# A change to a kernel

A Trainium2 kernel in raw Bass. Each change is traced through the code before it is run; then its result is given, and at the end why.

## The inputs

The reference program's inputs, by name, type and shape:

~~~text
L0_attn_x: float32 [1, 2048, 256]
L0_attn_Wq: float32 [256, 256]
L0_attn_bq: float32 [256]
L0_attn_Wk: float32 [256, 64]
L0_attn_bk: float32 [64]
L0_attn_Wv: float32 [256, 64]
L0_attn_bv: float32 [64]
L0_attn_Wo: float32 [256, 256]
L0_attn_bo: float32 [256]
L0_ffn_gate_w: float32 [64, 256]
L0_ffn_experts_w1: float32 [64, 176, 256]
L0_ffn_experts_w2: float32 [64, 256, 176]
L0_ffn_shared_gate_up: float32 [704, 256]
L0_ffn_shared_down: float32 [256, 352]
~~~

## The kernel

This version passes the check below. Parts that the changes do not touch are left out, as marked.

~~~python
import concourse.bass as bass
from concourse import mybir
from contextlib import ExitStack
import numpy as np
T, H = 2048, 256
NH, NKV, HD = 16, 4, 16
E, I, K = 64, 176, 6
SI = 2 * I
P = 128
NT = T // P
QB = 512
NB = T // QB
J = NH // NKV
HI = I // 2
CH = H // P
UNITS = NB * NKV
MROWS = 3
NBLK = 160
SLOTS = NBLK * P
STEP = 8
ROWS = T * K
RW = H + 1
EPS = 1e-5
BIG = -1.0e30
def preln_attention_moe(nc, x, w_qkv, b_q, b_k, b_v, b_o, w_o, gate, w_sh1, w_sh2, w1, w2, trig, cst, out):
    f32, bf16, i32, u32 = mybir.dt.float32, mybir.dt.bfloat16, mybir.dt.int32, mybir.dt.uint32
    ALU, ACT, AX = mybir.AluOpType, mybir.ActivationFunctionType, mybir.AxisListType
    ds = bass.ds
    xs_d = nc.dram_tensor("slot_rows", [SLOTS, RW], f32).ap()
    y_d = nc.dram_tensor("expert_rows", [ROWS, H], f32).ap()
    ctx = ExitStack()
    with ctx:
        def sb(name, shape, dt=f32):
            return ctx.enter_context(nc.sbuf_tensor(name, shape, dt))
        def sem(name):
            return ctx.enter_context(nc.semaphore(name))
        x_sb = sb("x_sb", [P, NT * H])
        wqkv = sb("wqkv", [P, CH, 384])
        bq, bk = sb("bq", [P, 2]), sb("bk", [32, 2])
        bv, bo = sb("bv", [P, NKV * HD]), sb("bo", [P, H])
        wo = sb("wo", [P, NKV, H])
        gate_sb = sb("gate_sb", [P, CH, E])
        sh1 = sb("sh1", [P, CH, 2 * SI])
        sh2 = sb("sh2", [HI, 4, H])
        c_sb = sb("c_sb", [P, cst.shape[1]])
        ident = c_sb[:, 0:128]
        qmask = c_sb[:, 128:640]
        kmask = c_sb[:, 640:768]
        iota_e = c_sb[:, 768:832]
        tri_before = c_sb[0:E, 832:896]
        tri_upto = c_sb[0:E, 896:960]
        blk_start = c_sb[0:E, 960:960 + NBLK]
        ones_col = c_sb[0:E, 1120:1121]
        ident16 = sb("ident16", [P, P], bf16)
        kmask16 = sb("kmask16", [P, P], bf16)
        stats = sb("stats", [P, NT, 6])
        mv = sb("mv", [P, NT * 2])
        rstd = sb("rstd", [P, NT])
        rs_tmp = sb("rs_tmp", [P, 2, NT])
        xn = sb("xn", [P, 4, H])
        xnT = sb("xnT", [P, CH, QB])
        q_aug = sb("q_aug", [P, UNITS, QB], bf16)
        k_pad = sb("k_pad", [P, J, NKV * T], bf16)
        v_all = sb("v_all", [P, NKV * NT * 32])
        v_cur = sb("v_cur", [P, NT, 32])
# ... lines 66 to 68 left out
        rot = o_nrm[:, 2 * T:4 * T].bitcast(bf16).rearrange("p (a t) -> p a t", a=4)
# ... lines 70 to 72 left out
        m_stage = sb("m_stage", [P, 4, P], bf16)
# ... lines 74 to 78 left out
        places = {"k_pad": [k_pad[:, :, :].rearrange("p a b -> p (a b)").bitcast(f32), 0, J * NKV * T // 2],
                  "o_nrm": [o_nrm[:, :], 0, UNITS * QB],
                  "p_ring": [p_ring[:, :, :].rearrange("p a b -> p (a b)"), 0, 8 * QB],
                  "q_aug": [q_aug[:, :, :].rearrange("p a b -> p (a b)").bitcast(f32), 0, UNITS * QB // 2]}
        def lt(n, dt=f32, rows=P, where="k_pad"):
            ap, at, size = places[where]
            places[where][1] += n
            assert at + n <= size, where
            return ap[0:rows, at:at + n] if dt == f32 else ap[0:rows, at:at + n].bitcast(dt)
# ... lines 88 to 115 left out
        bank = [ctx.enter_context(nc.psum_tensor(f"bank{n}", [P, 512], f32)) for n in range(8)]
        bank16 = [b[:, :].bitcast(bf16) for b in bank]
        S_Q = bank[0:4]
        S_K = bank[4:6]
        PV = bank[6]
        passed = sem("passed")
        ld_x = [sem(f"ld_x{n}") for n in range(4)]
        (ld_w, ld_c, ld_late, consts16, q_zeroed, k_zeroed, v_ones, dve, pool) = map(sem, (
            "ld_w", "ld_c", "ld_late", "consts16", "q_zeroed", "k_zeroed", "v_ones", "dve_chain", "pool_chain"))
        (xn_ready, xn_used, xnT_ready, q_mm, k_mm, v_mm, rot_terms, rot_done, qk_placed, v_done) = map(sem, (
            "xn_ready", "xn_used", "xnT_ready", "q_mm", "k_mm", "v_mm", "rot_terms", "rot_done",
            "qk_placed", "v_done"))
        (sq_ready, sq_used, sk_ready, p_ready, pv_done, v_staged, max_ready, split_done, mT_ready, mT_copied,
         mrow_placed, o_done, pv_copied, sums_moved, inverted, inv_moved, scale_ready,
         scale_row_set, xb_done) = map(sem, (
            "sq_ready", "sq_used", "sk_ready", "p_ready", "pv_done", "v_staged", "max_ready", "split_done",
            "mT_ready", "mT_copied", "mrow_placed", "o_done", "pv_copied", "sums_moved", "inverted",
            "inv_moved", "scale_ready", "scale_row_set", "xb_done"))
        (wo_mm, x1_done, xn2_ready, xn2_used, xn2T_ready, logit_mm, logit_sub,
         exp_done, chosen_ready) = map(sem, (
# ... lines 136 to 150 left out
        out_stored = [sem(f"out_stored{n}") for n in range(4)]
        def wait(eng, s, value):
            if not isinstance(value, int) or value > 0:
                eng.wait_ge(s, value)
        def wait_apart(eng, s, value):
            wait(eng, s, value)
            if not isinstance(value, int):
                eng.sem_inc(passed, 1)
        class Chain:
            def __init__(self, eng, s):
                self.eng, self.s, self.base, self.n = eng, s, 0, 0
            def link(self, ins):
                self.n += 1
                ins.then_inc(self.s, 1)
                wait_apart(self.eng, self.s, self.base + self.n)
            def enter(self, step, per):
                self.start, self.per = self.base + self.n, per
                self.base, self.n = step * per + self.start, 0
            def leave(self, steps):
                assert self.n == self.per
                self.base, self.n = self.start + steps * self.per, 0
        def key_tiles(b):
            return 4 * (b + 1)
        def tiles_before(b, g):
            return g * key_tiles(b) + 8 * b * (b + 1)
        def maxes_before(b, g):
            return g * (16 * (b + 1)) + 32 * b * (b + 1)
        def max_chunks(b):
            return [(tt, c, j) for tt in range(4) for c in range(b + 1) for j in range(J)]
        def bodies(eng, body):
            for g in range(2):
                body(0, g, 0, g + 2)
            for b in range(NB):
                if b:
                    with eng.Fori(0, 2) as g:
                        body(b, g, b, g + 2)
                if b + 1 < NB:
                    with eng.Fori(0, 2) as g:
                        body(b, g + 2, b + 1, g)
            for g in range(2):
                body(NB - 1, g + 2, None, g)
        def has_next(mb, mg):
            return mb is not None or mg == 0
        block = ctx.enter_context(nc.Block())
        @block.sync
        def _(sp):
            xt = x.rearrange("o (n p) h -> p (o n) h", p=P)
            xv = x_sb[:, :].rearrange("p (n h) -> p n h", h=H)
            sp.dma_start(xv[:, 0:4, :], xt[:, 0:4, :]).then_inc(ld_x[0], 16)
            sp.dma_start(c_sb[:, :], cst).then_inc(ld_c, 16)
            for n in range(1, 4):
                sp.dma_start(xv[:, 4 * n:4 * n + 4, :], xt[:, 4 * n:4 * n + 4, :]).then_inc(ld_x[n], 16)
            sp.dma_start(wqkv[:, :, :], w_qkv).then_inc(ld_w, 16)
            sp.dma_start(bq[:, :], b_q).then_inc(ld_w, 16)
            sp.dma_start(bk[:, :], b_k).then_inc(ld_w, 16)
            sp.dma_start(bv[:, :], b_v).then_inc(ld_w, 16)
            sp.dma_start(bo[:, :], b_o).then_inc(ld_w, 16)
            sp.dma_start(o_nrm[:, 0:2 * T], trig).then_inc(ld_w, 16)
            sp.dma_start(wo[:, :, :], w_o).then_inc(ld_late, 16)
            sp.dma_start(gate_sb[:, :, :], gate).then_inc(ld_late, 16)
            sp.dma_start(sh1[:, :, :], w_sh1).then_inc(ld_late, 16)
            sp.dma_start(sh2[:, :, :], w_sh2).then_inc(ld_late, 16)
            sp.wait_ge(q_zeroed, 1)
            sp.wait_ge(k_zeroed, 1)
            sp.wait_ge(rot_done, 4 * NB + 4)
            q_rows = q_aug[:, :, :].rearrange("p (b g) t -> p b g t", b=NB)
            for g in range(NKV):
                for j in range(J):
                    for part in range(2):
                        row = 32 * j + MROWS + 8 * part
                        src = 32 * j + 8 * g
                        sp.dma_start(q_rows[row:row + 8, :, g, :],
                                     rot[src:src + 8, part, :].rearrange("p (b t) -> p b t", b=NB)).then_inc(qk_placed, 16)
                        sp.dma_start(k_pad[row:row + 8, j, g * T:(g + 1) * T],
                                     rot[8 * g:8 * g + 8, 2 + part, :]).then_inc(qk_placed, 16)
            def place_max_rows(u):
                wait_apart(sp, mT_copied, u + 1)
                for j in range(J):
                    rows = slice(32 * j, 32 * j + MROWS)
                    sp.dma_start(q_aug[rows, ds(u, 1), :], m_T[rows, :].unsqueeze(1)).then_inc(mrow_placed, 16)
            def move_sums(u):
                wait_apart(sp, pv_copied, u + 1)
                wait(sp, inverted, u)
                for j in range(J):
                    sp.dma_start(sums[32 * j:32 * j + 32, :],
                                 heads[32 * j + HD:32 * j + HD + 1, :].rearrange("p (r c) -> p r c", c=16)).then_inc(sums_moved, 16)
                wait_apart(sp, inverted, u + 1)
                wait(sp, scale_ready, u)
                for j in range(J):
                    sp.dma_start(scale_row[32 * j:32 * j + 1, :].rearrange("p (r c) -> p r c", c=16),
                                 inv_sums[32 * j:32 * j + 32, :]).then_inc(inv_moved, 16)
            def body(b, g, mb, mg):
                if not (isinstance(g, int) and b + g == 0):
                    move_sums(g + (4 * b - 1))
                if has_next(mb, mg):
                    place_max_rows(g + (4 * b + 1))
# ... lines 247 to 251 left out
            def load_weights(it, s):
                expert = sp.value_load(eob[0:1, ds(it * STEP + s, 1)], min_val=0, max_val=E - 1)
                sp.wait_ge(down_mm, it * STEP + (s + 1))
                sp.dma_start(w1s[s % 4].unsqueeze(1), w1[:, ds(expert, 1), :, :]).then_inc(w_loaded[s % 4], 16)
                sp.dma_start(w2s[s % 4].unsqueeze(1), w2[:, ds(expert, 1), :, :]).then_inc(w_loaded[s % 4], 16)
            with sp.Fori(0, NBLK // STEP) as it:
                for s in range(STEP):
# ... lines 259 to 261 left out
            y_t = y_d.rearrange("(n p k) h -> p n (k h)", p=P, k=K)
            with sp.Fori(0, NT // 4) as it:
                for h in range(4):
                    sp.wait_ge(summed, it * 4 + (h + 1))
                    sp.dma_start(yk[h].unsqueeze(1), y_t[:, ds(it * 4 + h, 1), :]).then_inc(yk_loaded[h], 16)
        @block.gpsimd
        def _(gp):
            chain = Chain(gp, pool)
            chain.link(nc.gpsimd.memset(k_pad[:, :, :].rearrange("p a b -> p (a b)").bitcast(f32), 0.0))
            for j in range(J):
                chain.link(nc.gpsimd.memset(k_pad[32 * j:32 * j + MROWS, j, :], 1.0))
            gp.sem_inc(k_zeroed, 1)
            nc.gpsimd.memset(m_stage[:, :, :], 0.0)
            nc.gpsimd.memset(v_all[:, :], 16.0).then_inc(v_ones, 1)
            gp.sem_inc(rot_done, 4)
            with gp.Fori(0, NB) as b:
                for n, op in enumerate((ALU.subtract, ALU.add, ALU.subtract, ALU.add)):
                    rows = P if n < 2 else 32
                    gp.wait_ge(rot_terms, b * 8 + (2 * n + 2))
                    nc.gpsimd.tensor_tensor(rot[0:rows, n, ds(b * QB, QB)], p_ring[0:rows, 2 * n, :],
                                            p_ring[0:rows, 2 * n + 1, :], op).then_inc(rot_done, 1)
            def stage_v(b, g):
                nst, before = key_tiles(b), tiles_before(b, g)
                for st in range(nst):
                    wait_apart(gp, pv_done, before + (4 - nst + st + 1) if st < nst - 4 else before)
                    nc.gpsimd.tensor_copy(v_cur[:, st, :], v_all[:, ds(g * (NT * 32) + st * 32, 32)]).then_inc(v_staged, 1)
            def split(u):
                part = [m_stage[:, :, :].rearrange("p t (j r) -> p t j r", j=J)[:, :, :, r] for r in range(MROWS)]
                neg, r1, r2 = (t[:, :].rearrange("p (t j) -> p t j", t=4) for t in (m_neg, m_r1, m_r2))
                gp.wait_ge(max_ready, u + 1)
                wait_apart(gp, mT_ready, u)
                chain.link(nc.gpsimd.tensor_scalar(m_neg[:, :], m_row[:, :], -1.0, None, ALU.mult))
                chain.link(nc.gpsimd.tensor_copy(part[0], neg))
                chain.link(nc.gpsimd.tensor_tensor(r1, neg, part[0], ALU.subtract))
                chain.link(nc.gpsimd.tensor_copy(part[1], r1))
                chain.link(nc.gpsimd.tensor_tensor(r2, r1, part[1], ALU.subtract))
                nc.gpsimd.tensor_copy(part[2], r2).then_inc(split_done, 1)
            def normalise(u):
                gp.wait_ge(scale_ready, u + 1)
                nc.gpsimd.tensor_tensor(o_nrm[:, ds(u * QB, QB)], heads, scale, ALU.mult).then_inc(o_done, 1)
            def body(b, g, mb, mg):
                stage_v(b, g)
                if has_next(mb, mg):
                    chain.base, chain.n = g * 5 + (split_links + 5 * (4 * b + 1)), 0
                    split(g + (4 * b + 1))
                if not (isinstance(g, int) and b + g == 0):
                    normalise(g + (4 * b - 1))
            gp.wait_ge(v_done, NB + 1)
            split_links = chain.n
            split(0)
            bodies(gp, body)
            normalise(UNITS - 1)
            chain.base, chain.n = split_links + 5 * UNITS, 0
            gp.wait_ge(xn_ready, NT)
            for n in range(NT):
                nc.gpsimd.tensor_tensor(x_sb[:, n * H:(n + 1) * H], x_sb[:, n * H:(n + 1) * H], bo[:, :], ALU.add
                                        ).then_inc(xb_done, 1)
            gp.wait_ge(pv_done, tiles_before(NB - 1, NKV))
            nc.gpsimd.memset(ones_row, 1.0)
            nc.gpsimd.iota(row_i.rearrange("p (n k) -> p n k", k=K), [[P * K, NT], [1, K]], base=0, channel_multiplier=K
                           ).then_inc(late_consts, 1)
            gp.wait_ge(late_consts, 1)
            nc.gpsimd.tensor_copy(row_f, row_i).then_inc(late_consts, 1)
            gp.wait_ge(filled, 16 * UNITS)
            gp.wait_ge(slot_ready, 1)
            for n in range(NT):
                gp.wait_ge(staged, n + 1)
                for k in range(K):
                    at = n * K + k
                    gp.indirect_dma_start(
                        out=xs_d[:, :], out_offset=bass.IndirectOffsetOnAxis(ap=slot_i.bitcast(u32)[:, at:at + 1], axis=0),
                        in_=stage[n % 2][:, k, :], in_offset=None).then_inc(scattered[n % 2], 16)
            def scatter(it, s):
                gp.wait_ge(idy_ready, it * STEP + (s + 1 + STEP))
                wait_apart(gp, y_ready, it * STEP + (s + 3))
                gp.indirect_dma_start(
                    out=y_d[:, :], out_offset=bass.IndirectOffsetOnAxis(ap=ids_y[s].bitcast(u32), axis=0),
                    in_=ys[s], in_offset=None, bounds_check=ROWS - 1, oob_is_err=False).then_inc(y_stored[s], 16)
            with gp.Fori(0, NBLK // STEP) as it:
                for s in range(STEP):
                    scatter(it, s)
        @block.scalar
        def _(act):
            act.sem_inc(xnT_ready, 2)
            with act.Fori(0, NB) as b:
                act.wait_ge(xn_used, b * 4 + 8)
                act.wait_ge(v_mm, b + 1)
                for c in range(CH):
                    nc.scalar.copy(xnT[:, c, :], bank[c][:, :]).then_inc(xnT_ready, 1)
            def copy_max_rows(u):
                act.wait_ge(mT_ready, u + 1)
                wait(act, mrow_placed, u * (16 * J))
                nc.scalar.copy(m_T[:, :], bank16[7][:, 0:QB]).then_inc(mT_copied, 1)
            xs_fill = xs_d.rearrange("(b p) w -> p b w", p=P)
            act.wait_ge(fill_set, 1)
            def body(b, g, mb, mg):
                before = tiles_before(b, g)
                act.dma_start(xs_fill[:, ds((g + 4 * b) * (NBLK // UNITS), NBLK // UNITS), :],
                              fill.unsqueeze(1).to_broadcast([P, NBLK // UNITS, RW])).then_inc(filled, 16)
                for st in range(key_tiles(b)):
                    if st == key_tiles(b) - 1 and has_next(mb, mg):
                        copy_max_rows(g + (4 * b + 1))
                    at = 128 * max(0, st - 4 * b)
                    for j in range(J):
                        chunk = 4 * st + j
                        act.wait_ge(sk_ready, before * 4 + (chunk + 1))
                        if j == 0:
                            wait(act, pv_done, before + (st - 1))
                        nc.scalar.activation(p_ring[:, chunk % 8, at:QB], S_K[j % 2][:, at:QB], ACT.Exp).then_inc(p_ready, 1)
                act.wait_ge(pv_done, before + key_tiles(b))
                wait(act, o_done, g + 4 * b)
                nc.scalar.copy(heads, PV[:, :]).then_inc(pv_copied, 1)
            copy_max_rows(0)
            bodies(act, body)
            for b in range(NB):
                act.wait_ge(xn2_used, b + 1)
                for c in range(CH):
                    nc.scalar.copy(xn2T[:, c, b * QB:(b + 1) * QB], bank[2 + 2 * (b % 2) + c][:, :]).then_inc(xn2T_ready, 1)
            for h in range(2):
                act.wait_ge(logit_sub, h + 1)
# ... lines 382 to 386 left out
            def stage_tile(b, m):
                if isinstance(b, int):
                    wait(act, scattered[m % 2], m // 2 * (16 * K))
                else:
                    act.wait_ge(scattered[m % 2], b * (32 * K) + m // 2 * (16 * K))
                nc.scalar.copy(stage[m % 2][:, :, 0:H], xn2_all[:, ds(b * (4 * H) + m * H, H)].unsqueeze(1).to_broadcast([P, K, H]))
                nc.scalar.copy(stage[m % 2][:, :, H], row_f[:, ds(b * (4 * K) + m * K, K)]).then_inc(staged, 1)
            act.wait_ge(slot_ready, 1)
            act.wait_ge(xn2_ready, NT)
            act.wait_ge(late_consts, 2)
            def gates_and_tiles(b):
                for m in range(4):
                    act.wait_ge(sh_mm, b * 4 + (m + 1))
                    act.wait_ge(hs_ready, b * 4 + (m + 1))
                    nc.scalar.activation(sg[:, m % 2, :], bank[m % 2][0:HI, :], ACT.Silu).then_inc(sg_ready, 1)
                    stage_tile(b, m)
# ... lines 403 to 408 left out
            def load_rows(it, s):
                act.wait_ge(idy_ready, it * STEP + (s + 1))
                act.dma_start(xg[s].unsqueeze(1), xs_v[:, ds(it * STEP + s, 1), :]).then_inc(xg_loaded[s], 16)
            def silu(it, s):
                act.wait_ge(up_mm, it * STEP + (s + 3))
                act.wait_ge(down_mm, it * STEP + (s + 3))
                nc.scalar.activation(hT[s % 2], bank[2 + s % 2][0:HI, 0:2 * P], ACT.Silu).then_inc(h_ready, 1)
            def copy_y(it, s):
                act.wait_ge(down_mm, it * STEP + (s + 5))
                wait(act, y_stored[s], it * 16)
                nc.scalar.copy(ys[s], bank[4 + s % 2][:, 0:H]).then_inc(y_ready, 1)
            act.sem_inc(h_ready, 2)
            act.sem_inc(y_ready, 2)
# ... lines 422 to 424 left out
            def silu_and_copy(it):
                for s in range(STEP):
                    silu(it + (s + 1) // STEP, (s + 1) % STEP)
                    load_rows(it + (s + 6) // STEP, (s + 6) % STEP)
                    copy_y(it, s)
# ... lines 430 to 441 left out
            with act.Fori(0, NT // 4) as it:
                for h in range(4):
                    act.wait_ge(summed, it * 4 + (h + 5))
                    act.dma_start(out_t[:, ds(it * 4 + h, 1), :], acc[h].unsqueeze(1)).then_inc(out_stored[h], 16)
            for h in range(4):
                act.wait_ge(out_stored[h], 16 * (NT // 4) + 16)
        @block.vector
        def _(v):
            chain = Chain(v, dve)
            link = chain.link
            nc.vector.memset(q_aug[:, :, :].rearrange("p a b -> p (a b)").bitcast(f32), 0.0).then_inc(q_zeroed, 1)
            v.wait_ge(ld_c, 16)
            nc.vector.tensor_copy(ident16[:, :], ident)
            nc.vector.tensor_copy(kmask16[:, :], kmask).then_inc(consts16, 1)
            def inv_sqrt(n, at=0):
                var, y, y2, half = mv_all[:, at:at + n, 1], rstd[:, at:at + n], rs_tmp[:, 0, 0:n], rs_tmp[:, 1, 0:n]
                link(nc.vector.tensor_scalar(half, var, EPS, None, ALU.add))
                link(nc.vector.tensor_scalar(y2.bitcast(i32), half.bitcast(i32), 1, None, ALU.logical_shift_right))
                nc.vector.tensor_scalar(half, half, 0.5, None, ALU.mult)
                link(nc.vector.tensor_scalar(y.bitcast(i32), y2.bitcast(i32), -1.0, float(0x5F3759DF), ALU.mult, ALU.add))
                for _ in range(3):
                    link(nc.vector.scalar_tensor_tensor(y2, y, -1.0, y, ALU.mult, ALU.mult))
                    link(nc.vector.tensor_tensor(y2, y2, half, ALU.mult))
                    link(nc.vector.scalar_tensor_tensor(y, y2, 1.5, y, ALU.add, ALU.mult))
            mv_all = mv[:, :].rearrange("p (n w) -> p n w", w=2)
            for n in range(NT):
                if n % 4 == 0:
                    v.wait_ge(ld_x[n // 4], 16)
                last = nc.vector.bn_stats(stats[:, n, :], x_sb[:, n * H:(n + 1) * H])
            link(last)
            for n in range(NT):
                last = nc.vector.bn_aggr(mv[:, 2 * n:2 * n + 2], stats[:, n, :])
            link(last)
            inv_sqrt(NT)
            v.wait_ge(ld_w, 16 * 6)
            v.wait_ge(v_ones, 1)
            v_rows = v_all[:, :].rearrange("p (g m) -> p g m", g=NKV)
            v.sem_inc(v_done, 1)
            with v.Fori(0, NB) as b:
                v.wait_ge(xn_used, b * 4 + 4)
                for tt in range(4):
                    nc.vector.tensor_scalar(xn[:, tt, :], x_sb[:, ds(b * (4 * H) + tt * H, H)], mv[:, ds(b * 8 + 2 * tt, 1)],
                                            rstd[:, ds(b * 4 + tt, 1)], ALU.subtract, ALU.mult).then_inc(xn_ready, 1)
                v.wait_ge(rot_done, b * 4 + 4)
                for part, (mm, bias, rows) in enumerate(((q_mm, bq, P), (k_mm, bk, 32))):
                    even, odd = bank[2 + 2 * part][0:rows, :], bank[3 + 2 * part][0:rows, :]
                    v.wait_ge(mm, b + 1)
                    for n, (src, w, tabl) in enumerate(((even, 0, cos), (odd, 1, sin), (even, 0, sin), (odd, 1, cos))):
                        nc.vector.scalar_tensor_tensor(p_ring[0:rows, 4 * part + n, :], src, bias[0:rows, w:w + 1],
                                                       tabl[0:rows, ds(b * QB, QB)], ALU.add, ALU.mult).then_inc(rot_terms, 1)
                v.wait_ge(v_mm, b + 2)
                v_ps = bank[6][:, 0:4 * NKV * HD].rearrange("p (n g d) -> p n g d", n=4, g=NKV)
                bv_g = bv[:, :].rearrange("p (g d) -> p g d", g=NKV)
                for tt in range(4):
                    last = nc.vector.tensor_tensor(v_rows[:, :, ds(b * 128 + tt * 32, HD)], v_ps[:, tt, :, :], bv_g, ALU.add)
                last.then_inc(v_done, 1)
            nc.vector.memset(scale_row, 1.0).then_inc(scale_row_set, 1)
            v.wait_ge(xn_used, NT + 4)
            nc.vector.memset(fill, float(ROWS)).then_inc(fill_set, 1)
            def row_max(b, g, n):
                tt, c, j = max_chunks(b)[n]
                src = S_Q[n % 4]
                at = m_part[:, tt * J + j, c:c + 1]
                (v.wait_ge if c < b else lambda *a: wait_apart(v, *a))(sq_ready, maxes_before(b, g) + (n + 1))
                if c < b:
                    nc.vector.reduce_max(at, src[:, :], AX.X).then_inc(sq_used, 1)
                else:
                    w = 128 * (tt + 1)
                    nc.vector.tensor_tensor_reduce(out=src[:, 0:w], in0=src[:, 0:w], in1=qmask[:, 512 - w:512], scale=1.0,
                                                   scalar=-3.0e38, op0=ALU.add, op1=ALU.max, accum_out=at).then_inc(sq_used, 1)
            def row_max_all(b, g, u, between=None):
                wait_apart(v, max_ready, u)
                for n in range(16 * (b + 1)):
                    row_max(b, g, n)
                    if between:
                        between(n + 1)
                v.wait_ge(sq_used, maxes_before(b, g) + 16 * (b + 1))
                wait(v, split_done, u)
                nc.vector.reduce_max(m_row[:, :], m_part[:, :, 0:b + 1], AX.X).then_inc(max_ready, 1)
            def invert_sums(u):
                v.wait_ge(sums_moved, (u + 1) * (16 * J))
                nc.vector.reciprocal(inv_sums[:, :], sums[:, :]).then_inc(inverted, 1)
            def spread_scale(u):
                v.wait_ge(inv_moved, (u + 1) * (16 * J))
                wait_apart(v, o_done, u)
                nc.vector.stream_shuffle(scale, scale_row, [0] * 32).then_inc(scale_ready, 1)
            def body(b, g, mb, mg):
                def between(n):
                    if n == 8:
                        invert_sums(g + (4 * b - 1))
                    if n == 16:
                        spread_scale(g + (4 * b - 1))
                if isinstance(g, int) and b + g == 0:
                    between = None
                if mb is not None:
                    row_max_all(mb, mg, g + (4 * b + 2), between)
                else:
                    between(8)
                    between(16)
# ... lines 541 to 544 left out
            spread_scale(UNITS - 1)
            v.wait_ge(xb_done, NT)
            for h in range(2):
                tiles = range(8 * h, 8 * h + 8)
                for n in tiles:
                    xs = x_sb[:, n * H:(n + 1) * H]
                    v.wait_ge(wo_mm, n + 1)
                    nc.vector.tensor_tensor(xs, bank[n % 2][:, 0:H], xs, ALU.add).then_inc(x1_done, 1)
                v.wait_ge(x1_done, 8 * h + 8)
                for n in tiles:
# ... lines 555 to 563 left out
            def each(t):
                return t.rearrange("p (n e) -> p n e", n=8)
# ... lines 566 to 607 left out
            link(nc.vector.tensor_scalar(cnt[:, 3:4], bank[5][0:E, 0:1], -1.0, None, ALU.add))
            nc.vector.tensor_scalar(past_end, blk_start, cnt[:, 4:5], None, ALU.is_ge).then_inc(past_ready, 1)
            nc.vector.tensor_scalar(cum, cum, cnt[:, 3:4], None, ALU.add).then_inc(slotT_ready, 1)
            for n in range(2):
                v.wait_ge(slotT_mm, n + 1)
# ... lines 613 to 626 left out
            with v.Fori(0, NB) as b:
# ... lines 628 to 631 left out
                for tt in range(4):
                    xs = x_sb[:, ds(b * (4 * H) + tt * H, H)]
                    v.wait_ge(shd_mm, b * 4 + (tt + 5))
                    nc.vector.tensor_tensor(xs, bank[4 + tt % 2][:, 0:H], xs, ALU.add).then_inc(sh_added, 1)
            def rows_T(it, s):
                v.wait_ge(xg_T, it * STEP + (s + 5))
                v.wait_ge(up_mm, it * STEP + (s + 1))
                nc.vector.tensor_copy(xgT[s % 2], bank[s % 2][:, 0:H]).then_inc(xgT_ready, 1)
                wait(v, y_stored[s], it * 16)
                nc.vector.tensor_copy(ids_y[s], xg[s][:, H:RW]).then_inc(idy_ready, 1)
            v.sem_inc(xgT_ready, 2)
            v.sem_inc(idy_ready, STEP)
            def blocks(it):
                for s in range(STEP):
                    rows_T(it, s)
# ... lines 647 to 652 left out
            with v.Fori(0, NT // 4) as it:
                chain.enter(it, 4 * (K - 1))
                for h in range(4):
                    v.wait_ge(yk_loaded[h], it * 16 + 16)
                    v.wait_ge(out_stored[h], it * 16 + 16)
                    for k in range(K):
# ... lines 659 to 663 left out
                        else:
                            ins.then_inc(summed, 1)
                chain.leave(NT // 4)
        @block.tensor
        def _(pe):
            def mm(o, lhsT, rhs, first=True, last=True):
                return nc.tensor.matmul(o, lhsT, rhs, start=first, stop=last)
            pe.wait_ge(ld_c, 16)
            pe.wait_ge(ld_w, 16 * 6)
            pe.sem_inc(xn_used, 4)
            pe.sem_inc(v_mm, 1)
            with pe.Fori(0, NB) as b:
                pe.wait_ge(xnT_ready, b * 2 + 2)
                for tt in range(4):
                    pe.wait_ge(xn_ready, b * 4 + (tt + 1))
                    for c in range(CH):
                        last = nc.tensor.transpose(bank[c][:, tt * P:(tt + 1) * P], xn[:, tt, c * P:(c + 1) * P], ident)
                    last.then_inc(xn_used, 1)
                pe.wait_ge(xnT_ready, b * 2 + 4)
                pe.wait_ge(v_done, b + 1)
                cols = ((2, 0, P, q_mm), (3, P, P, q_mm), (4, 2 * P, 32, k_mm), (5, 2 * P + 32, 32, k_mm))
                for n, (bk_n, at, m, done) in enumerate(cols):
                    for c in range(CH):
                        last = mm(bank[bk_n][0:m, :], wqkv[:, c, at:at + m], xnT[:, c, :], c == 0, c == CH - 1)
                    if n % 2:
                        last.then_inc(done, 1)
                for tt in range(4):
                    for c in range(CH):
                        last = mm(bank[6][:, tt * 64:(tt + 1) * 64], xnT[:, c, tt * P:(tt + 1) * P],
                                  wqkv[:, c, 320:384], c == 0, c == CH - 1)
                last.then_inc(v_mm, 1)
            def score_q(b, g, n):
                tt, c, j = max_chunks(b)[n]
                w = QB if c < b else 128 * (tt + 1)
                before = maxes_before(b, g)
                wait(pe, sq_used, before + (n - 3))
                mm(S_Q[n % 4][:, 0:w], q_aug[:, ds(g + 4 * b, 1), tt * P:(tt + 1) * P].rearrange("p u t -> p (u t)"),
                   k_pad[:, j, ds(g * T + c * QB, w)]).then_inc(sq_ready, 1)
            def score_k(b, g, st, j):
                n, before = 4 * st + j, tiles_before(b, g)
                at = 128 * max(0, st - 4 * b)
                diagonal = st >= 4 * b
                wait(pe, p_ready, before * 4 + (n - 1))
                o = S_K[j % 2]
                last = mm(o[:, at:QB], k_pad[:, j, ds(g * T + st * P, P)],
                          q_aug[:, ds(g + 4 * b, 1), at:QB].rearrange("p u t -> p (u t)"), True, not diagonal)
                if diagonal:
                    last = mm(o[:, at:at + P], ident16[:, :], kmask16[:, :], False, True)
                last.then_inc(sk_ready, 1)
            def p_times_v(b, g, st):
                before = tiles_before(b, g)
                at = 128 * max(0, st - 4 * b)
                pe.wait_ge(p_ready, before * 4 + (4 * st + 4))
                pe.wait_ge(v_staged, before + (st + 1))
                if st == 0:
                    wait(pe, pv_copied, g + 4 * b)
                for j in range(J):
                    last = mm(PV[32 * j:32 * j + 32, at:QB], v_cur[:, st, :], p_ring[:, (4 * st + j) % 8, at:QB],
                              st == 0, st == key_tiles(b) - 1)
                last.then_inc(pv_done, 1)
            def transpose_max(u):
                pe.wait_ge(split_done, u + 1)
                wait(pe, mT_copied, u)
                for tt in range(4):
                    last = nc.tensor.transpose(bank16[7][:, tt * P:(tt + 1) * P], m_stage[:, tt, :], ident16[:, :])
                last.then_inc(mT_ready, 1)
            def body(b, g, mb, mg):
                nst = key_tiles(b)
                n_max = 16 * (mb + 1) if mb is not None else 0
                pe.wait_ge(mrow_placed, g * (16 * J) + (4 * b + 1) * 16 * J)
                for st in range(nst):
                    if st == nst - 2 and has_next(mb, mg):
                        transpose_max(g + (4 * b + 1))
                    todo = list(range(n_max * st // nst, n_max * (st + 1) // nst))
                    for j in range(J):
                        for n in todo[len(todo) * j // J:len(todo) * (j + 1) // J]:
                            score_q(mb, mg, n)
                        score_k(b, g, st, j)
                    if st:
                        p_times_v(b, g, st - 1)
                p_times_v(b, g, nst - 1)
            pe.wait_ge(consts16, 1)
            pe.wait_ge(qk_placed, 16 * 4 * NKV * J)
            for g in range(2):
                for n in range(16):
                    score_q(0, g, n)
            transpose_max(0)
            bodies(pe, body)
            pe.wait_ge(ld_late, 16 * 4)
            pe.wait_ge(o_done, UNITS)
            for n in range(NT):
                wait(pe, x1_done, n - 1)
                for g in range(NKV):
                    at = (n // 4 * NKV + g) * QB + n % 4 * P
                    last = mm(bank[n % 2][:, 0:H], o_nrm[:, at:at + P], wo[:, g, :], g == 0, g == NKV - 1)
                last.then_inc(wo_mm, 1)
            def xn2_to_T(b):
                wait(pe, xn2T_ready, 2 * (b - 1))
                for n in range(4 * b, 4 * b + 4):
                    pe.wait_ge(xn2_ready, n + 1)
                    for c in range(CH):
                        last = nc.tensor.transpose(bank[2 + 2 * (b % 2) + c][:, n % 4 * P:(n % 4 + 1) * P],
                                                   xn2_all[:, n * H + c * P:n * H + (c + 1) * P], ident)
                last.then_inc(xn2_used, 1)
# ... lines 768 to 809 left out
            def rows_T(it, s):
                pe.wait_ge(xg_loaded[s], it * 16 + 16)
                pe.wait_ge(xgT_ready, it * STEP + (s + 1))
                for c in range(CH):
                    last = nc.tensor.transpose(bank[s % 2][:, c * P:(c + 1) * P], xg[s][:, c * P:(c + 1) * P], ident)
                last.then_inc(xg_T, 1)
            def up(it, s):
                pe.wait_ge(w_loaded[s % 4], it * (STEP // 4 * 32) + (s // 4 * 32 + 32))
                pe.wait_ge(xgT_ready, it * STEP + (s + 3))
                pe.wait_ge(h_ready, it * STEP + (s + 1))
                for i in range(2):
                    for c in range(CH):
                        last = mm(bank[2 + s % 2][0:HI, i * P:(i + 1) * P], w1s[s % 4][:, c, i * HI:(i + 1) * HI],
                                  xgT[s % 2][:, c * P:(c + 1) * P], c == 0, c == CH - 1)
                last.then_inc(up_mm, 1)
            def down(it, s):
                pe.wait_ge(h_ready, it * STEP + (s + 3))
                pe.wait_ge(y_ready, it * STEP + (s + 1))
                for i in range(2):
                    last = mm(bank[4 + s % 2][:, 0:H], hT[s % 2][:, i * P:(i + 1) * P], w2s[s % 4][:, i, :], i == 0, i == 1)
                last.then_inc(down_mm, 1)
# ... lines 831 to 849 left out
_INS = ["x", "w_qkv", "b_q", "b_k", "b_v", "b_o", "w_o", "gate", "w_sh1", "w_sh2", "w1", "w2", "trig", "cst"]
def constants():
    freqs = (np.float32(10000.0) ** -(np.arange(0, H, 2, dtype=np.float32) / np.float32(H)))[:HD // 2]
    ang = np.outer(freqs, np.arange(T, dtype=np.float32)).astype(np.float32)
    rows = np.tile(ang.astype(np.float64), (P // (HD // 2), 1))
# ... lines 855 to 866 left out
def laid_out(a):
    def chunks(w, rows):
        return w.reshape(-1, rows, w.shape[-1]).transpose(1, 0, 2)
    def q_cols(w):
        w = w.reshape(-1, NKV, J, HD // 2, 2).transpose(0, 2, 1, 3, 4)
        return [w[..., n].reshape(w.shape[0], -1) for n in range(2)]
    def k_cols(w):
        w = w.reshape(-1, NKV, HD // 2, 2)
        return [w[..., n].reshape(w.shape[0], -1) for n in range(2)]
# ... lines 876 to 898 left out
def kernel(**inputs):
    import concourse.bacc as _bacc
    from concourse.bass_utils import run_bass_kernel_spmd as _run
    arrays = {f"in_{k}": np.ascontiguousarray(v) for k, v in laid_out({k: np.asarray(v) for k, v in inputs.items()}).items()}
    nc = _bacc.Bacc("TRN2", target_bir_lowering=False, num_devices=1)
    args = [nc.dram_tensor(f"in_{n}", arrays[f"in_{n}"].shape, mybir.dt.from_np(arrays[f"in_{n}"].dtype),
                           kind="ExternalInput").ap() for n in _INS]
    out = nc.dram_tensor("out", (1, T, H), mybir.dt.float32, kind="ExternalOutput").ap()
    preln_attention_moe(nc, *args, out)
    r = _run(nc, [arrays], core_ids=[0])
    return r.results[0]["out"]
~~~

## The check

Each version is built for the chip and then run in the instruction-level simulator with its race detector on. The run must end, and the outputs must be finite and agree with the reference within bounds. A version can fail by a data race, a semaphore race, a deadlock, NaN or inf, wrong values, a read of memory that it has not written, or a refusal by the build. The simulator fills memory that was never written with NaN and refuses most reads of bytes that still belong to an earlier tile.

## Change 1, to the kernel above

~~~diff
--- before.py
+++ after.py
@@ -26,6 +26,8 @@
     f32, bf16, i32, u32 = mybir.dt.float32, mybir.dt.bfloat16, mybir.dt.int32, mybir.dt.uint32
     ALU, ACT, AX = mybir.AluOpType, mybir.ActivationFunctionType, mybir.AxisListType
     ds = bass.ds
+    q_d = nc.dram_tensor("rotated_q", [NB, J, NKV, HD, QB], bf16).ap()
+    k_d = nc.dram_tensor("rotated_k", [NB, NKV, HD, QB], bf16).ap()
     xs_d = nc.dram_tensor("slot_rows", [SLOTS, RW], f32).ap()
     y_d = nc.dram_tensor("expert_rows", [ROWS, H], f32).ap()
     ctx = ExitStack()
@@ -51,6 +53,7 @@
         tri_upto = c_sb[0:E, 896:960]
         blk_start = c_sb[0:E, 960:960 + NBLK]
         ones_col = c_sb[0:E, 1120:1121]
+        zero = sb("zero", [P, 1])
         ident16 = sb("ident16", [P, P], bf16)
         kmask16 = sb("kmask16", [P, P], bf16)
         stats = sb("stats", [P, NT, 6])
@@ -120,8 +123,8 @@
         PV = bank[6]
         passed = sem("passed")
         ld_x = [sem(f"ld_x{n}") for n in range(4)]
-        (ld_w, ld_c, ld_late, consts16, q_zeroed, k_zeroed, v_ones, dve, pool) = map(sem, (
-            "ld_w", "ld_c", "ld_late", "consts16", "q_zeroed", "k_zeroed", "v_ones", "dve_chain", "pool_chain"))
+        (ld_w, ld_qkv, k_ones, rot_stored, zero_set, ld_c, ld_late, consts16, q_zeroed, k_zeroed, v_ones, dve, pool) = map(sem, (
+            "ld_w", "ld_qkv", "k_ones", "rot_stored", "zero_set", "ld_c", "ld_late", "consts16", "q_zeroed", "k_zeroed", "v_ones", "dve_chain", "pool_chain"))
         (xn_ready, xn_used, xnT_ready, q_mm, k_mm, v_mm, rot_terms, rot_done, qk_placed, v_done) = map(sem, (
             "xn_ready", "xn_used", "xnT_ready", "q_mm", "k_mm", "v_mm", "rot_terms", "rot_done",
             "qk_placed", "v_done"))
@@ -198,9 +201,9 @@
             xv = x_sb[:, :].rearrange("p (n h) -> p n h", h=H)
             sp.dma_start(xv[:, 0:4, :], xt[:, 0:4, :]).then_inc(ld_x[0], 16)
             sp.dma_start(c_sb[:, :], cst).then_inc(ld_c, 16)
+            sp.dma_start(wqkv[:, :, :], w_qkv).then_inc(ld_qkv, 16)
             for n in range(1, 4):
                 sp.dma_start(xv[:, 4 * n:4 * n + 4, :], xt[:, 4 * n:4 * n + 4, :]).then_inc(ld_x[n], 16)
-            sp.dma_start(wqkv[:, :, :], w_qkv).then_inc(ld_w, 16)
             sp.dma_start(bq[:, :], b_q).then_inc(ld_w, 16)
             sp.dma_start(bk[:, :], b_k).then_inc(ld_w, 16)
             sp.dma_start(bv[:, :], b_v).then_inc(ld_w, 16)
@@ -211,18 +214,22 @@
             sp.dma_start(sh1[:, :, :], w_sh1).then_inc(ld_late, 16)
             sp.dma_start(sh2[:, :, :], w_sh2).then_inc(ld_late, 16)
             sp.wait_ge(q_zeroed, 1)
-            sp.wait_ge(k_zeroed, 1)
-            sp.wait_ge(rot_done, 4 * NB + 4)
-            q_rows = q_aug[:, :, :].rearrange("p (b g) t -> p b g t", b=NB)
-            for g in range(NKV):
+            sp.wait_ge(k_ones, 1)
+            sp.sem_inc(qk_placed, 32 * J)
+            with sp.Fori(0, NB) as b:
+                sp.wait_ge(rot_done, b * 4 + 8)
+                sp.dma_start(q_d[ds(b, 1)].rearrange("b j g (i a) t -> (b j g i) a t", a=2),
+                             rot[:, 0:2, ds(b * QB, QB)]).then_inc(rot_stored, 16)
+                sp.dma_start(k_d[ds(b, 1)].rearrange("b g (i a) t -> (b g i) a t", a=2),
+                             rot[0:32, 2:4, ds(b * QB, QB)]).then_inc(rot_stored, 16)
+                sp.wait_ge(rot_stored, b * 32 + 32)
+                sp.wait_ge(qk_placed, b * (32 * J) + 32 * J)
                 for j in range(J):
-                    for part in range(2):
-                        row = 32 * j + MROWS + 8 * part
-                        src = 32 * j + 8 * g
-                        sp.dma_start(q_rows[row:row + 8, :, g, :],
-                                     rot[src:src + 8, part, :].rearrange("p (b t) -> p b t", b=NB)).then_inc(qk_placed, 16)
-                        sp.dma_start(k_pad[row:row + 8, j, g * T:(g + 1) * T],
-                                     rot[8 * g:8 * g + 8, 2 + part, :]).then_inc(qk_placed, 16)
+                    rows = slice(32 * j + MROWS, 32 * j + MROWS + HD)
+                    sp.dma_start(q_aug[rows, ds(b * NKV, NKV), :],
+                                 q_d[ds(b, 1), j].rearrange("b g r t -> (b r) g t")).then_inc(qk_placed, 16)
+                    sp.dma_start(k_pad[rows, j, :].rearrange("p (g t) -> p g t", g=NKV)[:, :, ds(b * QB, QB)],
+                                 k_d[ds(b, 1)].rearrange("b g r t -> (b r) g t")).then_inc(qk_placed, 16)
             def place_max_rows(u):
                 wait_apart(sp, mT_copied, u + 1)
                 for j in range(J):
@@ -267,12 +274,12 @@
         @block.gpsimd
         def _(gp):
             chain = Chain(gp, pool)
-            chain.link(nc.gpsimd.memset(k_pad[:, :, :].rearrange("p a b -> p (a b)").bitcast(f32), 0.0))
+            nc.gpsimd.memset(v_all[:, :], 16.0).then_inc(v_ones, 1)
+            chain.link(nc.gpsimd.memset(m_stage[:, :, :], 0.0))
             for j in range(J):
+                gp.wait_ge(k_zeroed, j + 1)
                 chain.link(nc.gpsimd.memset(k_pad[32 * j:32 * j + MROWS, j, :], 1.0))
-            gp.sem_inc(k_zeroed, 1)
-            nc.gpsimd.memset(m_stage[:, :, :], 0.0)
-            nc.gpsimd.memset(v_all[:, :], 16.0).then_inc(v_ones, 1)
+            gp.sem_inc(k_ones, 1)
             gp.sem_inc(rot_done, 4)
             with gp.Fori(0, NB) as b:
                 for n, op in enumerate((ALU.subtract, ALU.add, ALU.subtract, ALU.add)):
@@ -307,15 +314,16 @@
                 if not (isinstance(g, int) and b + g == 0):
                     normalise(g + (4 * b - 1))
             gp.wait_ge(v_done, NB + 1)
+            gp.wait_ge(xn_ready, NT)
+            gp.wait_ge(ld_w, 16 * 5)
+            for n in range(NT):
+                nc.gpsimd.tensor_tensor(x_sb[:, n * H:(n + 1) * H], x_sb[:, n * H:(n + 1) * H], bo[:, :], ALU.add
+                                        ).then_inc(xb_done, 1)
             split_links = chain.n
             split(0)
             bodies(gp, body)
             normalise(UNITS - 1)
             chain.base, chain.n = split_links + 5 * UNITS, 0
-            gp.wait_ge(xn_ready, NT)
-            for n in range(NT):
-                nc.gpsimd.tensor_tensor(x_sb[:, n * H:(n + 1) * H], x_sb[:, n * H:(n + 1) * H], bo[:, :], ALU.add
-                                        ).then_inc(xb_done, 1)
             gp.wait_ge(pv_done, tiles_before(NB - 1, NKV))
             nc.gpsimd.memset(ones_row, 1.0)
             nc.gpsimd.iota(row_i.rearrange("p (n k) -> p n k", k=K), [[P * K, NT], [1, K]], base=0, channel_multiplier=K
@@ -342,6 +350,9 @@
                     scatter(it, s)
         @block.scalar
         def _(act):
+            act.wait_ge(zero_set, 1)
+            for j in range(J):
+                nc.scalar.copy(k_pad[:, j, :].bitcast(f32), zero[:, :].to_broadcast([P, NKV * T // 2])).then_inc(k_zeroed, 1)
             act.sem_inc(xnT_ready, 2)
             with act.Fori(0, NB) as b:
                 act.wait_ge(xn_used, b * 4 + 8)
@@ -354,6 +365,7 @@
                 nc.scalar.copy(m_T[:, :], bank16[7][:, 0:QB]).then_inc(mT_copied, 1)
             xs_fill = xs_d.rearrange("(b p) w -> p b w", p=P)
             act.wait_ge(fill_set, 1)
+            act.wait_ge(rot_done, NB * 4 + 4)
             def body(b, g, mb, mg):
                 before = tiles_before(b, g)
                 act.dma_start(xs_fill[:, ds((g + 4 * b) * (NBLK // UNITS), NBLK // UNITS), :],
@@ -449,6 +461,7 @@
         def _(v):
             chain = Chain(v, dve)
             link = chain.link
+            nc.vector.memset(zero[:, :], 0.0).then_inc(zero_set, 1)
             nc.vector.memset(q_aug[:, :, :].rearrange("p a b -> p (a b)").bitcast(f32), 0.0).then_inc(q_zeroed, 1)
             v.wait_ge(ld_c, 16)
             nc.vector.tensor_copy(ident16[:, :], ident)
@@ -464,27 +477,26 @@
                     link(nc.vector.tensor_tensor(y2, y2, half, ALU.mult))
                     link(nc.vector.scalar_tensor_tensor(y, y2, 1.5, y, ALU.add, ALU.mult))
             mv_all = mv[:, :].rearrange("p (n w) -> p n w", w=2)
-            for n in range(NT):
-                if n % 4 == 0:
-                    v.wait_ge(ld_x[n // 4], 16)
-                last = nc.vector.bn_stats(stats[:, n, :], x_sb[:, n * H:(n + 1) * H])
-            link(last)
-            for n in range(NT):
-                last = nc.vector.bn_aggr(mv[:, 2 * n:2 * n + 2], stats[:, n, :])
-            link(last)
-            inv_sqrt(NT)
-            v.wait_ge(ld_w, 16 * 6)
-            v.wait_ge(v_ones, 1)
-            v_rows = v_all[:, :].rearrange("p (g m) -> p g m", g=NKV)
-            v.sem_inc(v_done, 1)
-            with v.Fori(0, NB) as b:
-                v.wait_ge(xn_used, b * 4 + 4)
+            def statistics(tiles):
+                for n in tiles:
+                    if n % 4 == 0:
+                        v.wait_ge(ld_x[n // 4], 16)
+                    last = nc.vector.bn_stats(stats[:, n, :], x_sb[:, n * H:(n + 1) * H])
+                link(last)
+                for n in tiles:
+                    last = nc.vector.bn_aggr(mv[:, 2 * n:2 * n + 2], stats[:, n, :])
+                link(last)
+                inv_sqrt(len(tiles), tiles[0])
+            def normalise_rows(b, used):
+                wait(v, xn_used, used)
                 for tt in range(4):
                     nc.vector.tensor_scalar(xn[:, tt, :], x_sb[:, ds(b * (4 * H) + tt * H, H)], mv[:, ds(b * 8 + 2 * tt, 1)],
                                             rstd[:, ds(b * 4 + tt, 1)], ALU.subtract, ALU.mult).then_inc(xn_ready, 1)
-                v.wait_ge(rot_done, b * 4 + 4)
+            v_rows = v_all[:, :].rearrange("p (g m) -> p g m", g=NKV)
+            def biases_and_rotation(b):
                 for part, (mm, bias, rows) in enumerate(((q_mm, bq, P), (k_mm, bk, 32))):
                     even, odd = bank[2 + 2 * part][0:rows, :], bank[3 + 2 * part][0:rows, :]
+                    v.wait_ge(rot_done, b * 4 + (2 * part + 2))
                     v.wait_ge(mm, b + 1)
                     for n, (src, w, tabl) in enumerate(((even, 0, cos), (odd, 1, sin), (even, 0, sin), (odd, 1, cos))):
                         nc.vector.scalar_tensor_tensor(p_ring[0:rows, 4 * part + n, :], src, bias[0:rows, w:w + 1],
@@ -495,6 +507,16 @@
                 for tt in range(4):
                     last = nc.vector.tensor_tensor(v_rows[:, :, ds(b * 128 + tt * 32, HD)], v_ps[:, tt, :, :], bv_g, ALU.add)
                 last.then_inc(v_done, 1)
+            statistics(range(4))
+            normalise_rows(0, 0)
+            statistics(range(4, NT))
+            v.wait_ge(ld_w, 16 * 5)
+            v.wait_ge(v_ones, 1)
+            v.sem_inc(v_done, 1)
+            with v.Fori(0, NB - 1) as b:
+                normalise_rows(b + 1, b * 4 + 8)
+                biases_and_rotation(b)
+            biases_and_rotation(NB - 1)
             nc.vector.memset(scale_row, 1.0).then_inc(scale_row_set, 1)
             v.wait_ge(xn_used, NT + 4)
             nc.vector.memset(fill, float(ROWS)).then_inc(fill_set, 1)
@@ -669,29 +691,38 @@
             def mm(o, lhsT, rhs, first=True, last=True):
                 return nc.tensor.matmul(o, lhsT, rhs, start=first, stop=last)
             pe.wait_ge(ld_c, 16)
-            pe.wait_ge(ld_w, 16 * 6)
+            pe.wait_ge(ld_qkv, 16)
             pe.sem_inc(xn_used, 4)
             pe.sem_inc(v_mm, 1)
-            with pe.Fori(0, NB) as b:
-                pe.wait_ge(xnT_ready, b * 2 + 2)
+            def rows_to_T(b):
                 for tt in range(4):
                     pe.wait_ge(xn_ready, b * 4 + (tt + 1))
                     for c in range(CH):
                         last = nc.tensor.transpose(bank[c][:, tt * P:(tt + 1) * P], xn[:, tt, c * P:(c + 1) * P], ident)
                     last.then_inc(xn_used, 1)
+            def qkv(b):
                 pe.wait_ge(xnT_ready, b * 2 + 4)
-                pe.wait_ge(v_done, b + 1)
                 cols = ((2, 0, P, q_mm), (3, P, P, q_mm), (4, 2 * P, 32, k_mm), (5, 2 * P + 32, 32, k_mm))
                 for n, (bk_n, at, m, done) in enumerate(cols):
+                    if n % 2 == 0:
+                        wait(pe, rot_terms, b * 8 + (2 * n - 4))
                     for c in range(CH):
                         last = mm(bank[bk_n][0:m, :], wqkv[:, c, at:at + m], xnT[:, c, :], c == 0, c == CH - 1)
                     if n % 2:
                         last.then_inc(done, 1)
+                pe.wait_ge(v_done, b + 1)
                 for tt in range(4):
                     for c in range(CH):
                         last = mm(bank[6][:, tt * 64:(tt + 1) * 64], xnT[:, c, tt * P:(tt + 1) * P],
                                   wqkv[:, c, 320:384], c == 0, c == CH - 1)
                 last.then_inc(v_mm, 1)
+            rows_to_T(0)
+            qkv(0)
+            rows_to_T(1)
+            with pe.Fori(1, NB - 1) as b:
+                qkv(b)
+                rows_to_T(b + 1)
+            qkv(NB - 1)
             def score_q(b, g, n):
                 tt, c, j = max_chunks(b)[n]
                 w = QB if c < b else 128 * (tt + 1)
@@ -730,6 +761,8 @@
             def body(b, g, mb, mg):
                 nst = key_tiles(b)
                 n_max = 16 * (mb + 1) if mb is not None else 0
+                if mb is not None:
+                    pe.wait_ge(qk_placed, 32 * J * (mb + 2))
                 pe.wait_ge(mrow_placed, g * (16 * J) + (4 * b + 1) * 16 * J)
                 for st in range(nst):
                     if st == nst - 2 and has_next(mb, mg):
@@ -743,7 +776,8 @@
                         p_times_v(b, g, st - 1)
                 p_times_v(b, g, nst - 1)
             pe.wait_ge(consts16, 1)
-            pe.wait_ge(qk_placed, 16 * 4 * NKV * J)
+            pe.wait_ge(v_done, NB + 1)
+            pe.wait_ge(qk_placed, 32 * J * 2)
             for g in range(2):
                 for n in range(16):
                     score_q(0, g, n)
~~~

### Trace

**Step 1. The hunks in order.**
- New DRAM tensors `q_d` and `k_d`; new SBUF `zero [P,1]`; new semaphores `ld_qkv`, `k_ones`, `rot_stored`, `zero_set`.
- sync: `wqkv` loads on `ld_qkv`. Placement becomes a loop over `b` through DRAM, and `qk_placed` starts at `32 * J`.
- gpsimd: `v_all` and `m_stage` are set first, the ones rows of `k_pad` wait on `k_zeroed`, then `k_ones`. The `bo` add on `x_sb` moves before `split(0)`.
- scalar: zeroes `k_pad`, and waits for `rot_done` before the bodies.
- vector: `zero` memset, statistics in two parts, `xn` one block ahead, finer `rot_done` waits.
- tensor: `rows_to_T` and `qkv` are pipelined, with waits on `rot_terms`; new waits on `qk_placed` and `v_done`.

**Step 2. Load counts.** `ld_w` now has bq, bk, bv, bo and trig: 5 × 16 = 80. The waits of vector and gpsimd ask for `16 * 5`. Of the loaded tensors PE reads only `ident` and `wqkv` in this phase; `ld_c` and `ld_qkv` cover them. These counts agree.

**Step 3. `k_pad` initialisation.** `k_pad[:, j, :]` is 8192 bf16, or 4096 f32, equal to `NKV * T // 2`. The source is `zero`, written before `zero_set`. ScalarE may read and write SBUF. Can ones be overwritten by zeros? The ones for `j` wait for `k_zeroed >= j + 1`, and each ones memset is linked. `k_ones` rises after four copies and four completed memsets. sync waits for it before any DMA into `k_pad`. The chain is scalar, gpsimd, sync, `qk_placed`, PE, so the padding rows are also ordered before PE reads.

**Step 4. Pool chain.** Formerly one zero memset and four ones gave 5 links. Now `m_stage` and four ones give 5, so `split_links` is still consistent. `m_stage` is complete before `split`. `v_all` signals `v_ones`, which vector awaits before adding V.

**Step 5. `xn` and transposes.** `xn_used` starts at 4. `normalise_rows(0, 0)` skips its wait; nothing has read `xn`. Trip b=0 writes block 1 after `xn_used >= 8`, all eight transposes of block 0. Trip b=2 writes block 3 after 16, block 2 transposed. PE runs T(0), qkv(0), T(1), then qkv(1), T(2), qkv(2), T(3), then qkv(3).

Question: is bank 0 or 1 overwritten before ScalarE copies it, now that `xnT_ready >= b*2+2` is gone? T(1) follows qkv(0), which waited for 4 = 2 + 2 copies; T(3) follows qkv(2), which waited for 8. Those waits replace the removed one. ScalarE overwrites `xnT` for block b only after `v_mm >= b + 1`, the last reader of block b-1.

**Step 6. Projection banks and `p_ring`.** qkv(0) has wait values -4 and 0, which `wait` skips. At b=1 banks 2 and 3 need `rot_terms >= 4`, the four q terms; banks 4 and 5 need 8. At b=3 they are 20 and 24, matching 8 terms a block. Bank 6 waits for `v_done >= b + 1`.

For `p_ring`, slots 0 to 3 at block b wait for `rot_done >= 4b + 2`: 4 initially, 4(b-1), and two operations of block b-1. Slots 4 to 7 wait for 4b + 4. At b=3 these are 14 and 16. The readers are finished.

**Step 7. Could this pipeline stop?** Vector trip 0 needs T(0), then qkv(0); that asks of vector only `v_done >= 1`, incremented before the loop. Trip 1 needs T(1), after qkv(0). qkv(1) needs the terms and V of block 0, issued in trip 0. Trip 2 has the same shape, and the final `biases_and_rotation(3)` follows T(3), whose rows trip 2 wrote. gpsimd awaits zeroing by scalar, which awaits only `zero`. No cycle appears.

**Step 8. Statistics.** `inv_sqrt(4, 0)` and `inv_sqrt(12, 4)` share `rs_tmp`. The final `y` of the first call is linked with a completion wait, so reuse is ordered. `bn_aggr` is linked before its result is read. `x_sb` pieces are awaited at tiles 0, 4, 8, 12.

**Step 9. DRAM layout.** q store: 1·4·4·8 = 128 rows, each `[2, 512]`; row `32j + 8g + i` equals the old `src`. k store: 4·8 = 32 rows. Head rows become `2i + a` instead of `8 * part + i`. Does that change scores? q and k use the same permutation of the contracted rows, so the dot product is unchanged apart from summation order.

The load views are `[16, 4, 512]` on both sides. Unit `b * NKV + g` matches `q_rows`, and the k columns are `g*T + b*QB`. The group `(b r)` joins a dimension of size 1 with 16 rows. Its strides do not chain, but with count 1 it addresses nothing else; builder handling is not printed.

**Step 10. DMA ordering.** sync waits for `rot_done >= 4b + 8`: initial 4 and 4(b+1). It then waits for `rot_stored >= 32b + 32` before reading DRAM. The Trainium skill's DMA page says queue order does not order dependent transfers and the full completion count does; that wait supplies it.

`qk_placed` begins at 128, with 8 × 16 = 128 per block. Trip b waits for 128(b+1) before adding more, so partial increments of a later block cannot satisfy an earlier threshold. PE waits for 256 before block 0, and 384, 512, 640 at `mb` 1, 2, 3. Later DMAs write other units and columns than those PE is reading.

**Step 11. Aliases and the attention start.** PE writes banks 2 and 3 once only block 0 is placed. Are vector's block 3 reads over? PE first awaits `v_done >= NB + 1`, incremented by vector's last add, after those reads on its strict FIFO queue; this also frees bank 6. ScalarE's `Exp` overwrites `p_ring` only after `rot_done >= 20`, the last rotation read.

`rot` occupies units 8 to 15 of `o_nrm`. Could `normalise(8)` overwrite data still being stored? sync passes `rot_stored >= 128` before leaving its loop, and all later sum moves are issued from sync after that. `scale_ready` depends on them, so this closes. The trig half is last read before `v_done` reaches 5, which gpsimd awaits.

**Step 12. The moved `bo` add.** It waits for `xn_ready >= 16`, hence every normalising read of `x_sb`, and for all of `ld_w`. Vector waits for `xb_done >= NT` before the residual. Some aliases (lines 66 to 78 and 88 to 115) are left out and cannot be judged.

**Step 13. Weighing.** No race, missing count or cycle follows from the printed lines. Growth is two DRAM tensors, one small SBUF column and four semaphores. The riskiest new access is PE reading `k_pad` and `q_aug` while later blocks are still landing; `pe.wait_ge(qk_placed, 32 * J * (mb + 2))` closes it, together with sync's exact per-block wait. The forecast is a pass, with small doubt over the `(b r)` view and hidden aliases.

Verdict before the run: it passes the check (chance of passing: 84 in 100).

### Result

The version passed the check.

## Why change 1 passed

A near version failed with a data race:

~~~text
PsumBankConflict: PSUM bank conflict (core 0): PE WRITE(bank2) and the earlier DVE READ(bank2) both use PSUM bank 2, partitions 0-31, and nothing orders them: the earlier instruction is DVE instruction #117 and engine PE is only synchronized with DVE instructions through #114.
[cut]
~~~

From that version to this one:

~~~diff
--- before.py
+++ after.py
@@ -366,4 +366,5 @@
             xs_fill = xs_d.rearrange("(b p) w -> p b w", p=P)
             act.wait_ge(fill_set, 1)
+            act.wait_ge(rot_done, NB * 4 + 4)
             def body(b, g, mb, mg):
                 before = tiles_before(b, g)
@@ -776,4 +777,5 @@
                 p_times_v(b, g, nst - 1)
             pe.wait_ge(consts16, 1)
+            pe.wait_ge(v_done, NB + 1)
             pe.wait_ge(qk_placed, 32 * J * 2)
             for g in range(2):
~~~

The easiest break is PE's reuse of the projection banks for attention scores. `S_Q = bank[0:4]`, so the third `score_q` writes bank 2, while DVE's last rotation still reads `even` from bank 2 in `biases_and_rotation(NB - 1)`.

The old kernel was protected by `pe.wait_ge(qk_placed, 16 * 4 * NKV * J)`. That was every placement, issued behind `rot_done` at `4 * NB + 4` and so behind all of DVE's terms. The new `pe.wait_ge(qk_placed, 32 * J * 2)` is 256, which proves only block 0. PE's other waits on DVE, inside `qkv(NB - 1)`, reach `rot_terms` 24 and `v_done` 4, both block 2.

`pe.wait_ge(v_done, NB + 1)` supplies the missing edge: 5 comes from DVE's final V add, behind those reads. The near version lacks it, and its message says PE is synchronized with DVE only through #114 while #117 reads bank 2. Likely #114 is block 2's last V add and #117 block 3's second `even` read.

The rule, in the message and on the skill's PSUM page, is that two engines on one bank and quadrant must be ordered. The other added line, `act.wait_ge(rot_done, NB * 4 + 4)`, orders Pool's `p_ring` reads before ScalarE continues; this message does not test it.

On a chip. No chip run of this version is shown, and a pass in the simulator leaves that open.

The trace in hindsight. The forecast was right. Step 11 decided it: it asked whether DVE's block 3 reads of banks 2 and 3 were over, and closed that with `v_done >= NB + 1`, the line whose absence gave the near version's conflict. Recounted: `qk_placed` thresholds 256, 384, 512 and 640, `rot_terms` 20 and 24, and `rot_done` 14 and 16 all agree with the code. Step 13 named the `k_pad` and `q_aug` reads as riskiest; the near run shows a failure at the bank handover instead. Steps 9 and 12 left the `(b r)` view and the unprinted aliases open; the pass settles both for the build and the simulator only.

To carry over. When a wait for all of a phase is narrowed to its first block, list every PSUM bank the next phase reuses and check that some remaining wait reaches the other engine's last read of it.
